# A change to a kernel

A Trainium2 kernel in Tile for eight cores. Each change is traced through the code before it is run; then its result is given, and at the end why.

## The inputs

From the reference program:

~~~python
kernel_name = 'mk_sandwich_d1_jaxref_r4_f4a655'
~~~

The reference program's inputs, by name, type and shape, before any split over the cores:

~~~text
L0_attn_x: bfloat16 [4, 1024, 256]
L0_attn_norm_w: bfloat16 [256]
L0_attn_in_proj_w: bfloat16 [256, 1024]
L0_attn_conv_w: bfloat16 [512, 1, 4]
L0_attn_dt_w: bfloat16 [512, 512]
L0_attn_dt_b: bfloat16 [512]
L0_attn_A_log: bfloat16 [512, 16]
L0_attn_B_w: bfloat16 [512, 16]
L0_attn_C_w: bfloat16 [512, 16]
L0_attn_D_skip: bfloat16 [512]
L0_attn_out_proj_w: bfloat16 [512, 256]
L0_ffn_gate_w: bfloat16 [256, 8]
L0_ffn_Wg: bfloat16 [8, 256, 704]
L0_ffn_Wu: bfloat16 [8, 256, 704]
L0_ffn_Wd: bfloat16 [8, 704, 256]
L0_ffn_Sg: bfloat16 [256, 352]
L0_ffn_Su: bfloat16 [256, 352]
L0_ffn_Sd: bfloat16 [352, 256]
~~~

## The kernel

This version passes the check below. Lines that stand in the diff are not repeated here, as marked.

~~~python
# ... lines 1 to 3 stand in the diff
from concourse.libnrt import (
    PhysicalAddress,
    TRN2_NUM_CORES_PER_NODE,
    get_dma_mask_from_physical,
    logical_to_physical_core_id,
)
from concourse.kernels.custom_comms.operand import DstId, remote_transfer
from concourse.masks import make_identity
F32, F16, BF = mybir.dt.float32, mybir.dt.float16, mybir.dt.bfloat16
ACT = mybir.ActivationFunctionType
# ... lines 14 to 24 stand in the diff
        "L0_attn_dt_w": (None, "hbm"),
        "L0_attn_dt_b": ("hbm",),
# ... lines 27 to 32 stand in the diff
    I = {k.replace("L0_attn_", "").replace("L0_ffn_", ""): v for k, v in ins.items()}
    out = outs[0]
    pid = Y.partition_id()
# ... lines 36 to 42 stand in the diff
        big = es.enter_context(tc.sbuf_pool(name="big", bufs=1))
        st = es.enter_context(tc.sbuf_pool(name="st", bufs=4))
        dr = es.enter_context(tc.tile_pool(name="dr", bufs=1, space=bass.MemoryType.DRAM))
        xin = cst.tile([128, 8, D], BF, name="xin")
# ... lines 47 to 242 stand in the diff
        G.memset(wd[64:128, :, 5, :], 0.0)
# ... lines 244 to 290 stand in the diff
            pdt = [pdn.tile([128, D], F32, name=f"pdn{t}") for t in range(4)]
            for e in list(range(NE)) + [NE]:
                nm = 6 if e < NE else 3
                if e < NE:
                    pcb = pf.tile([128, 512], F32, name="pu")
                    P.matmul(pcb[:], lhsT=sel[:, e, :], rhs=combT[:], start=True, stop=True)
                    xs = wk.tile([128, 2, 512], F16, name="xs")
                    V.tensor_tensor(out=xs[:], in0=zT[:], in1=pcb[:].unsqueeze(1).broadcast_to([128, 2, 512]), op=OP.mult)
                    W1, W2, W3 = wg[:, e], wu[:, e], wd[:, e]
                else:
                    xs = zT
                    W1, W2, W3 = sg[:], su[:], sd[:]
                hb = wk.tile([128, 6, 512], BF, name="hb")
                for m in range(nm):
                    pg = pf.tile([128, 512], F32, name="pg")
                    pu = pf.tile([128, 512], F32, name="pu")
                    for k in range(2):
                        P.matmul(pg[:], lhsT=W1[:, k, m * 128:(m + 1) * 128], rhs=zT[:, k, :], start=(k == 0), stop=(k == 1))
                    for k in range(2):
                        P.matmul(pu[:], lhsT=W2[:, k, m * 128:(m + 1) * 128], rhs=xs[:, k, :], start=(k == 0), stop=(k == 1))
                    sl = wk.tile([128, 512], F32, name="sl")
                    S.activation(out=sl[:], in_=pg[:], func=ACT.Silu)
                    V.tensor_tensor(out=hb[:, m, :], in0=sl[:], in1=pu[:], op=OP.mult)
# ... lines 314 to 330 stand in the diff
~~~

## The check

Each version is built for the chip and then run in the instruction-level simulator with its race detector on. The run must end, and the outputs must be finite and agree with the reference within bounds. A version can fail by a data race, a semaphore race, a deadlock, NaN or inf, wrong values, a read of memory that it has not written, or a refusal by the build. The simulator fills memory that was never written with NaN and refuses most reads of bytes that still belong to an earlier tile. Tile gives a tile its slot at its first write; tiles of one tag take their slots in the order in which the code first writes them, while other ready work may be reordered; a deadlock over slots is found when the kernel is built.

## Change 1, to the kernel above

~~~diff
--- before.py
+++ after.py
@@ -1,3 +1,4 @@
+import contextlib
 import concourse.bass as bass
 import concourse.tile as tile
 from concourse import mybir
@@ -14,11 +15,11 @@
 OP = mybir.AluOpType
 GROUPS = [list(range(8))]
 T, D, DI, NS, NE, IM, ISH = 1024, 256, 512, 16, 8, 704, 352
-TC = 256
-NCH = T // TC
-HC = TC // 2
+CHUNKS = [(0, 128), (128, 128), (256, 256), (512, 256), (768, 256)]
+TM = 256
+NCH = 4
+HC = 128
 PAD = 2
-L = TC + PAD
 def input_shard_spec():
     return {
         "L0_attn_x": (("core_a", "core_b"), None, None),
@@ -27,6 +28,9 @@
         "L0_attn_A_log": ("hbm", None),
         "L0_attn_D_skip": ("hbm",),
     }
+def core_at(arm, rank):
+    base = arm.logical - arm.logical % 8
+    return logical_to_physical_core_id((base + rank) % TRN2_NUM_CORES_PER_NODE, arm.node_id_4, trn_type="TRN2")
 def kernel(tc, ins, outs):
     nc = tc.nc
     V, S, G, P, Y = nc.vector, nc.scalar, nc.gpsimd, nc.tensor, nc.sync
@@ -36,7 +40,6 @@
     hh = Y.snap(pid % 2)
     own = Y.snap(hh * 256)
     oth = Y.snap(256 - hh * 256)
-    import contextlib
     es = contextlib.ExitStack()
     with es:
         cst = es.enter_context(tc.sbuf_pool(name="cst", bufs=1))
@@ -47,196 +50,336 @@
         xsrc = I["x"][0, :, :].rearrange("(n p) d -> p n d", p=128)
         win = cst.tile([128, 2, 1024], BF, name="win")
         wsrc = I["in_proj_w"][:, :].rearrange("(k p) m -> p k m", p=128)
-        Y.dma_start(out=xin[:, 0:2, :], in_=xsrc[:, 0:2, :])
-        for j, o in ((0, own), (1, oth)):
-            Y.dma_start(out=win[:, :, j * 256:(j + 1) * 256], in_=wsrc[:, :, bass.ds(o, 256)])
-            Y.dma_start(out=win[:, :, 512 + j * 256:512 + (j + 1) * 256], in_=wsrc[:, :, bass.ds(o + 512, 256)])
-        nw = cst.tile([128, 2], BF, name="nw")
-        S.dma_start(out=nw[:], in_=I["norm_w"][:].rearrange("(k p) -> p k", p=128), )
         cw = cst.tile([128, 4, 4], BF, name="cw")
         csrc = I["conv_w"][:, 0, :]
         wdt = cst.tile([128, 4, 256], BF, name="wdt")
         wbc = cst.tile([128, 4, 32], BF, name="wbc")
         wo = cst.tile([128, 4, 256], BF, name="wo")
-        for j, o in ((0, own), (1, oth)):
+        S.dma_start(out=xin[:, 0:1, :], in_=xsrc[:, 0:1, :])
+        HALF = ((0, own), (1, oth))
+        for j, o in HALF:
+            Y.dma_start(out=win[:, :, 512 + j * 256:512 + (j + 1) * 256], in_=wsrc[:, :, bass.ds(o + 512, 256)])
+            Y.dma_start(out=win[:, :, j * 256:(j + 1) * 256], in_=wsrc[:, :, bass.ds(o, 256)])
+            Y.dma_start(out=cw[:, 2 * j:2 * j + 2, :], in_=csrc[bass.ds(o, 256), :].rearrange("(k p) c -> p k c", p=128))
+        nw = cst.tile([128, 2], BF, name="nw")
+        S.dma_start(out=nw[:], in_=I["norm_w"][:].rearrange("(k p) -> p k", p=128))
+        S.dma_start(out=xin[:, 1:8, :], in_=xsrc[:, 1:8, :])
+        for j, o in HALF:
             sl = slice(2 * j, 2 * j + 2)
-            Y.dma_start(out=cw[:, sl, :], in_=csrc[bass.ds(o, 256), :].rearrange("(k p) c -> p k c", p=128))
-            Y.dma_start(out=wdt[:, sl, :], in_=I["dt_w"][bass.ds(o, 256), :].rearrange("(k p) c -> p k c", p=128))
             Y.dma_start(out=wbc[:, sl, 0:16], in_=I["B_w"][bass.ds(o, 256), :].rearrange("(k p) c -> p k c", p=128))
             Y.dma_start(out=wbc[:, sl, 16:32], in_=I["C_w"][bass.ds(o, 256), :].rearrange("(k p) c -> p k c", p=128))
+            Y.dma_start(out=wdt[:, sl, :], in_=I["dt_w"][bass.ds(o, 256), :].rearrange("(k p) c -> p k c", p=128))
         dtb = cst.tile([128, 2], BF, name="dtb")
         S.dma_start(out=dtb[:], in_=I["dt_b"][:].rearrange("(k p) -> p k", p=128))
         dsk = cst.tile([128, 2], BF, name="dsk")
         S.dma_start(out=dsk[:], in_=I["D_skip"][:].rearrange("(k p) -> p k", p=128))
         alog = cst.tile([128, 2, 16], BF, name="alog")
         S.dma_start(out=alog[:], in_=I["A_log"][:, :].rearrange("(k p) s -> p k s", p=128))
-        Y.dma_start(out=xin[:, 2:8, :], in_=xsrc[:, 2:8, :])
-        for j, o in ((0, own), (1, oth)):
-            Y.dma_start(out=wo[:, 2 * j:2 * j + 2, :], in_=I["out_proj_w"][bass.ds(o, 256), :].rearrange("(k p) c -> p k c", p=128))
-        gw = cst.tile([128, 2, 8], BF, name="gw")
-        S.dma_start(out=gw[:], in_=I["gate_w"][:, :].rearrange("(k p) e -> p k e", p=128))
-        xo = cst.tile([128, NCH, D], BF, name="xo")
-        Y.dma_start(out=xo[:], in_=I["x"][0, :, :].rearrange("(c hf p) d -> p hf c d", hf=2, p=128)[:, bass.ds(hh, 1), :, :].squeeze(1) if False else
-                    I["x"][0, :, :].rearrange("(c hf p) d -> hf p c d", hf=2, p=128)[bass.ds(hh, 1), :, :, :].rearrange("o p c d -> (o p) c d"))
         ident = cst.tile([128, 128], F16, name="ident")
         make_identity(nc, ident[:])
-        cwf = cst.tile([128, 4, 4], F32, name="cwf")
-        V.tensor_scalar(out=cwf[:], in0=cw[:], scalar1=0.5, scalar2=None, op0=OP.mult)
-        cdg = cst.tile([128, 4, 4, 128], F16, name="cdg")
-        for j in range(4):
-            for k in range(4):
-                V.tensor_scalar(out=cdg[:, j, k, :], in0=ident[:], scalar1=cwf[:, j, k:k + 1], scalar2=None, op0=OP.mult)
-        dskf = cst.tile([128, 2], F32, name="dskf")
-        V.tensor_copy(out=dskf[:], in_=dsk[:])
-        ddg = cst.tile([128, 2, 128], F16, name="ddg")
-        for j in range(2):
-            V.tensor_scalar(out=ddg[:, j, :], in0=ident[:], scalar1=dskf[:, j:j + 1], scalar2=None, op0=OP.mult)
-        nwf = cst.tile([128, 2], F32, name="nwf")
-        V.tensor_copy(out=nwf[:], in_=nw[:])
-        dtbf = cst.tile([128, 2], F32, name="dtbf")
-        V.tensor_copy(out=dtbf[:], in_=dtb[:])
         nhalf = cst.tile([128, 8], F32, name="nhalf")
         G.memset(nhalf[:], -0.5)
+        cwf = cst.tile([128, 4, 4], F32, name="cwf")
+        cdg = cst.tile([128, 4, 4, 128], F16, name="cdg")
+        dskf = cst.tile([128, 2], F32, name="dskf")
+        ddg = cst.tile([128, 2, 128], F16, name="ddg")
+        nwf = cst.tile([128, 2], F32, name="nwf")
+        dtbf = cst.tile([128, 2], F32, name="dtbf")
         Aneg = cst.tile([128, 2, 16], F32, name="Aneg")
-        S.activation(out=Aneg[:], in_=alog[:], func=ACT.Exp)
-        V.tensor_scalar(out=Aneg[:], in0=Aneg[:], scalar1=-1.0, scalar2=None, op0=OP.mult)
         wg = big.tile([128, NE, 2, 768], BF, name="wg")
         wu = big.tile([128, NE, 2, 768], BF, name="wu")
         sg = big.tile([128, 2, 384], BF, name="sg")
         su = big.tile([128, 2, 384], BF, name="su")
         sd = big.tile([128, 3, 256], BF, name="sd")
-        G.memset(wg[:, :, :, IM:], 0.0)
-        G.memset(wu[:, :, :, IM:], 0.0)
-        G.memset(sg[:, :, ISH:], 0.0)
-        G.memset(su[:, :, ISH:], 0.0)
-        G.memset(sd[96:128, 2, :], 0.0)
-        for e in range(NE):
-            Y.dma_start(out=wg[:, e, :, 0:IM], in_=I["Wg"][e].rearrange("(k p) i -> p k i", p=128))
-            Y.dma_start(out=wu[:, e, :, 0:IM], in_=I["Wu"][e].rearrange("(k p) i -> p k i", p=128))
-        Y.dma_start(out=sg[:, :, 0:ISH], in_=I["Sg"][:, :].rearrange("(k p) i -> p k i", p=128))
-        Y.dma_start(out=su[:, :, 0:ISH], in_=I["Su"][:, :].rearrange("(k p) i -> p k i", p=128))
-        Y.dma_start(out=sd[:, 0:2, :], in_=I["Sd"][0:256, :].rearrange("(k p) d -> p k d", p=128))
-        Y.dma_start(out=sd[0:96, 2, :], in_=I["Sd"][256:352, :])
+        gw = cst.tile([128, 2, 8], BF, name="gw")
+        xo = cst.tile([128, NCH, D], BF, name="xo")
+        def load_weights(part):
+            if part == 0:
+                for j, o in HALF:
+                    Y.dma_start(out=wo[:, 2 * j:2 * j + 2, :], in_=I["out_proj_w"][bass.ds(o, 256), :].rearrange("(k p) c -> p k c", p=128))
+                Y.dma_start(out=gw[:], in_=I["gate_w"][:, :].rearrange("(k p) e -> p k e", p=128))
+                Y.dma_start(out=xo[:], in_=I["x"][0, :, :].rearrange("(c hf p) d -> hf p c d", hf=2, p=128)[bass.ds(hh, 1), :, :, :].rearrange("o p c d -> (o p) c d"))
+                Y.dma_start(out=sg[:, :, 0:ISH], in_=I["Sg"][:, :].rearrange("(k p) i -> p k i", p=128))
+                Y.dma_start(out=su[:, :, 0:ISH], in_=I["Su"][:, :].rearrange("(k p) i -> p k i", p=128))
+                Y.dma_start(out=sd[:, 0:2, :], in_=I["Sd"][0:256, :].rearrange("(k p) d -> p k d", p=128))
+                Y.dma_start(out=sd[0:96, 2, :], in_=I["Sd"][256:352, :])
+            for e in range(2 * part, 2 * part + 2):
+                Y.dma_start(out=wg[:, e, :, 0:IM], in_=I["Wg"][e].rearrange("(k p) i -> p k i", p=128))
+                Y.dma_start(out=wu[:, e, :, 0:IM], in_=I["Wu"][e].rearrange("(k p) i -> p k i", p=128))
         ybuf = big.tile([128, 2, NCH, 2, HC], F16, name="ybuf")
         yrecv = big.tile([128, NCH, 2, HC], F16, name="yrecv")
+        yown = big.tile([128, NCH, 2, HC], F16, name="yown")
+        zT = big.tile([128, 2, 512], F16, name="zT")
+        x1 = big.tile([128, NCH, D], F32, name="x1")
+        combT = big.tile([8, 512], F16, name="combT")
+        fin = big.tile([128, NCH, D], BF, name="fin")
+        hv = V.snap(V.partition_id() % 2)
         def rstd_of(var_ap, eps, n, tag, mul=1.0):
-            r = st.tile([128, n], F32, name=tag)
+            r = st.tile([128, n], F32, name=tag + str(n))
             V.tensor_scalar(out=r[:], in0=var_ap, scalar1=mul, scalar2=eps, op0=OP.mult, op1=OP.add)
             G.tensor_tensor(out=r[:], in0=r[:], in1=nhalf[:, 0:n], op=OP.pow)
             return r
-        def ln_stats(src, tag):
-            s6 = st.tile([128, 6], F32, name="s6" + tag)
-            mv = st.tile([128, 2], F32, name="mv" + tag)
-            V.bn_stats(out=s6[:], in_=src)
-            V.bn_aggr(out=mv[:], in_=s6[:])
+        def stats(srcs, tag):
+            n = len(srcs)
+            mv = st.tile([128, n, 2], F32, name=f"mv{tag}{n}")
+            for i, s in enumerate(srcs):
+                s6 = st.tile([128, 6], F32, name="s6" + tag)
+                V.bn_stats(out=s6[:], in_=s)
+                V.bn_aggr(out=mv[:, i, :], in_=s6[:])
             return mv
-        hprev = [None, None]
+        def neg_mean_r(mv, r, n, tag):
+            m = st.tile([128, n], F32, name=f"nm{tag}{n}")
+            V.scalar_tensor_tensor(out=m[:], in0=mv[:, :, 0], scalar=-1.0, in1=r[:], op0=OP.mult, op1=OP.mult)
+            return m
+        def pair_exchange(c0, c1, name):
+            dst = yrecv[:, c0:c1].rearrange("p c j t -> p (c j t)")
+            with tc.collective(replica_groups=GROUPS, shared_outs=[dst], sems=1, stream=name) as tcc:
+                for arm in tc.SwitchCoreId([mybir.EngineType.Pool], n=4 * TRN2_NUM_CORES_PER_NODE):
+                    rank = arm.logical % 8
+                    ph = core_at(arm, rank ^ 1)
+                    pa = PhysicalAddress.from_phys(ph)
+                    mask = get_dma_mask_from_physical(arm.pa.phys, ph)
+                    src = ybuf[:, (rank ^ 1) % 2, c0:c1].rearrange("p c j t -> p (c j t)")
+                    tcc.remote_dma_fused([remote_transfer(dst_ids=[DstId(rid=pa.rid, pnc=pa.pnc)], dma_engine_mask=mask,
+                                                          remote_sem=tcc.sems[0].sem, src=src, dst=dst)])
+                    tcc.wait_inc(tcc.sems[0], bin(mask).count("1"), acquire=[dst])
+            w = (c1 - c0) * 256
+            V.tensor_copy(out=yown[:, c0:c1].rearrange("p c j t -> p (c j t)"),
+                          in_=ybuf[:].rearrange("p q c j t -> p (q c j t)")[:, bass.ds(hv * 1024 + c0 * 256, w)])
         with tc.sbuf_pool(name="ph", bufs=1) as ph, tc.psum_pool(name="pm", bufs=2) as pm, tc.psum_pool(name="pt", bufs=2) as pt, tc.psum_pool(name="py", bufs=1) as py, tc.sbuf_pool(name="wk1", bufs=2) as wk:
+            xnT = ph.tile([128, 2, T], F16, name="xnT")
             xi = ph.tile([128, 4, 4 + T], F16, name="xi")
-            xc = ph.tile([128, 4, T], F16, name="xc")
             V.memset(xi[:, :, 0:4], 0.0)
-            abuf = [ph.tile([128, NS, L], F16, name=f"a{j}") for j in range(2)]
-            bbuf = [ph.tile([128, NS, L], F16, name=f"b{j}") for j in range(2)]
-            for j in range(2):
-                G.memset(abuf[j][:, :, 0:PAD], 0.0)
-                G.memset(bbuf[j][:, :, 0:PAD], 0.0)
-            def prelude(c):
-                xnT = wk.tile([128, 2, TC], F16, name="xnT")
-                ptr = pt.tile([128, 2, TC], F16, name="ptr")
-                for t in range(TC // 128):
-                    x_t = xin[:, c * (TC // 128) + t, :]
-                    mv = ln_stats(x_t, "p")
-                    r2 = rstd_of(mv[:, 1:2], 1e-11, 1, "rp", mul=1.0 + 1e-6)
+            abuf = [ph.tile([128, NS * (TM + PAD)], F16, name=f"a{j}") for j in range(2)]
+            bbuf = [ph.tile([128, NS * (TM + PAD)], F16, name=f"b{j}") for j in range(2)]
+            hlast = [ph.tile([128, NS, 1], F16, name=f"hl{j}") for j in range(2)]
+            def view(buf, n):
+                return buf[:, 0:NS * (n + PAD)].rearrange("p (s t) -> p s t", s=NS)
+            def set_pads(j, n, e):
+                e.memset(view(abuf[j], n)[:, :, 0:PAD], 0.0)
+                e.memset(view(bbuf[j], n)[:, :, 0:PAD], 0.0)
+            def norm_tiles(lo, hi):
+                mv = stats([xin[:, t, :] for t in range(lo, hi)], "p")
+                r2 = rstd_of(mv[:, :, 1], 1e-11, hi - lo, "rp", mul=1.0 + 1e-6)
+                return mv, r2
+            def xn_tiles(lo, hi, base, mv, r2):
+                n = hi - lo
+                ptr = pt.tile([128, 2, n * 128], F16, name="ptr")
+                for t in range(lo, hi):
                     xn = wk.tile([128, D], F16, name="xn")
-                    V.tensor_scalar(out=xn[:], in0=x_t, scalar1=mv[:, 0:1], scalar2=r2[:], op0=OP.subtract, op1=OP.mult)
-                    for k in range(2):
-                        P.transpose(ptr[:, k, t * 128:(t + 1) * 128], xn[:, k * 128:(k + 1) * 128], ident[:])
+                    V.tensor_scalar(out=xn[:], in0=xin[:, t, :], scalar1=mv[:, t - base, 0:1], scalar2=r2[:, t - base:t - base + 1], op0=OP.subtract, op1=OP.mult)
+                    for k in range(2):
+                        P.transpose(ptr[:, k, (t - lo) * 128:(t - lo + 1) * 128], xn[:, k * 128:(k + 1) * 128], ident[:])
                 for k in range(2):
-                    S.activation(out=xnT[:, k, :], in_=ptr[:, k, :], func=ACT.Copy, scale=nwf[:, k:k + 1])
-                c0 = c * TC
+                    S.activation(out=xnT[:, k, lo * 128:hi * 128], in_=ptr[:, k, :], func=ACT.Copy, scale=nwf[:, k:k + 1])
+            state = {}
+            def stage_b(i):
+                t0, n = CHUNKS[i]
                 for j in range(4):
-                    px = pm.tile([128, TC], F32, name="px")
-                    pg = pm.tile([128, TC], F32, name="pg")
-                    for k in range(2):
-                        P.matmul(px[:], lhsT=win[:, k, j * 128:(j + 1) * 128], rhs=xnT[:, k, :], start=(k == 0), stop=(k == 1))
-                    for k in range(2):
-                        P.matmul(pg[:], lhsT=win[:, k, 512 + j * 128:512 + (j + 1) * 128], rhs=xnT[:, k, :], start=(k == 0), stop=(k == 1))
-                    th = wk.tile([128, TC], F32, name="th")
-                    S.activation(out=th[:], in_=pg[:], func=ACT.Tanh, scale=0.5)
-                    sg_ = wk.tile([128, TC], F32, name="sgate")
-                    V.scalar_tensor_tensor(out=sg_[:], in0=th[:], scalar=1.0, in1=pg[:], op0=OP.add, op1=OP.mult)
-                    V.tensor_tensor(out=xi[:, j, 4 + c0:4 + c0 + TC], in0=sg_[:], in1=px[:], op=OP.mult)
+                    px = pm.tile([128, n], F32, name="px")
+                    pg = pm.tile([128, n], F32, name="pg")
+                    for k in range(2):
+                        P.matmul(pg[:], lhsT=win[:, k, 512 + j * 128:512 + (j + 1) * 128], rhs=xnT[:, k, t0:t0 + n], start=(k == 0), stop=(k == 1))
+                    for k in range(2):
+                        P.matmul(px[:], lhsT=win[:, k, j * 128:(j + 1) * 128], rhs=xnT[:, k, t0:t0 + n], start=(k == 0), stop=(k == 1))
+                    sg_ = wk.tile([128, n], F32, name="sgate")
+                    S.activation(out=sg_[:], in_=pg[:], func=ACT.Silu)
+                    V.tensor_tensor(out=xi[:, j, 4 + t0:4 + t0 + n], in0=sg_[:], in1=px[:], op=OP.mult)
+            def stage_c(i):
+                t0, n = CHUNKS[i]
+                xc = wk.tile([128, 4, n], F16, name="xc")
                 for j in range(4):
-                    pc = pm.tile([128, TC], F32, name="px")
+                    pc = pm.tile([128, n], F32, name="px")
                     for k in range(4):
-                        P.matmul(pc[:], lhsT=cdg[:, j, k, :], rhs=xi[:, j, c0 + 1 + k:c0 + 1 + k + TC], start=(k == 0), stop=(k == 3))
-                    S.activation(out=xc[:, j, c0:c0 + TC], in_=pc[:], func=ACT.Copy)
-                pb = pm.tile([32, TC], F32, name="pg")
+                        P.matmul(pc[:], lhsT=cdg[:, j, k, :], rhs=xi[:, j, t0 + 1 + k:t0 + 1 + k + n], start=(k == 0), stop=(k == 3))
+                    S.activation(out=xc[:, j, :], in_=pc[:], func=ACT.Copy)
+                pb = pm.tile([32, n], F32, name="pg")
                 for k in range(4):
-                    P.matmul(pb[:], lhsT=wbc[:, k, :], rhs=xc[:, k, c0:c0 + TC], start=(k == 0), stop=(k == 3))
-                bc = wk.tile([32, TC], F16, name="bc")
+                    P.matmul(pb[:], lhsT=wbc[:, k, :], rhs=xc[:, k, :], start=(k == 0), stop=(k == 3))
+                bc = wk.tile([32, n], F16, name="bc")
                 S.activation(out=bc[:], in_=pb[:], func=ACT.Copy)
-                bcd = dr.tile([32, TC], F16, name=f"bcd{c}")
+                bcd = dr.tile([32, n], F16, name=f"bcd{i}")
                 Y.dma_start(out=bcd[:], in_=bc[:])
-                bcb = wk.tile([128, 32, TC], F16, name="bcb")
+                bcb = wk.tile([128, 32, n], F16, name="bcb")
                 for q in range(2):
                     Y.dma_start(out=bcb[:, q * 16:(q + 1) * 16, :], in_=bcd[q * 16:(q + 1) * 16, :].partition_broadcast(128))
-                dts, us = [], []
+                dts = []
                 for j in range(2):
-                    pd = pm.tile([128, TC], F32, name="pg")
+                    pd = pm.tile([128, n], F32, name="pg")
                     for k in range(4):
-                        P.matmul(pd[:], lhsT=wdt[:, k, j * 128:(j + 1) * 128], rhs=xc[:, k, c0:c0 + TC], start=(k == 0), stop=(k == 3))
-                    dt = wk.tile([128, TC], F32, name=f"dt{j}")
+                        P.matmul(pd[:], lhsT=wdt[:, k, j * 128:(j + 1) * 128], rhs=xc[:, k, :], start=(k == 0), stop=(k == 3))
+                    dt = wk.tile([128, n], F32, name=f"dt{j}")
                     S.activation(out=dt[:], in_=pd[:], func=ACT.Softplus, bias=dtbf[:, j:j + 1])
-                    u = wk.tile([128, TC], F16, name=f"u{j}")
-                    V.tensor_tensor(out=u[:], in0=dt[:], in1=xc[:, j, c0:c0 + TC], op=OP.mult)
                     dts.append(dt)
-                    us.append(u)
-                return dts, us, bcb
-            def scan(c, pre):
-                dts, us, bcb = pre
-                c0 = c * TC
+                us = [wk.tile([128, n], F16, name=f"u{j}") for j in range(2)]
+                state[i] = (xc, bcb, dts, us)
+            def stage_u(i):
+                xc, bcb, dts, us = state[i]
                 for j in range(2):
-                    a, b = abuf[j], bbuf[j]
-                    for s in range(NS):
-                        S.activation(out=a[:, s, PAD:], in_=dts[j][:], func=ACT.Exp, scale=Aneg[:, j, s:s + 1])
-                    for e, lo, hi in ((V, 0, 16),):
-                        e.tensor_tensor(out=b[:, lo:hi, PAD:], in0=us[j][:].unsqueeze(1).broadcast_to([128, hi - lo, TC]), in1=bcb[:, lo:hi, :], op=OP.mult)
-                    if c > 0:
-                        V.tensor_copy(out=b[:, :, PAD - 1:PAD], in_=hprev[j][:, :, L - 1:L])
-                    h = b
-                    V.tensor_tensor_scan(out=h[:].rearrange("p s t -> p (s t)"), data0=a[:].rearrange("p s t -> p (s t)"),
-                                         data1=b[:].rearrange("p s t -> p (s t)"), initial=0.0, op0=OP.mult, op1=OP.add)
-                    hprev[j] = h
-                    ch = wk.tile([128, NS, TC], F16, name="ch")
-                    for e, lo, hi in ((V, 0, 8), (G, 8, 16)):
-                        e.tensor_tensor(out=ch[:, lo:hi, :], in0=h[:, lo:hi, PAD:], in1=bcb[:, 16 + lo:16 + hi, :], op=OP.mult)
-                    pyt = py.tile([128, TC], F32, name=f"py{j}")
-                    P.matmul(pyt[:], lhsT=ddg[:, j, :], rhs=xc[:, j, c0:c0 + TC], start=True, stop=False)
-                    for s in range(NS):
-                        P.matmul(pyt[:], lhsT=ident[:], rhs=ch[:, s, :], start=False, stop=(s == NS - 1))
-                    S.activation(out=ybuf[:, :, c, j, :], in_=pyt[:].rearrange("p (q t) -> p q t", q=2), func=ACT.Copy)
-            pre = prelude(0)
-            for c in range(NCH):
-                nxt = prelude(c + 1) if c + 1 < NCH else None
-                scan(c, pre)
-                pre = nxt
-        def pair_exchange(dst, src_of):
-            with tc.collective(replica_groups=GROUPS, shared_outs=[dst], sems=1, stream='pair') as tcc:
-                for arm in tc.SwitchCoreId([mybir.EngineType.Pool], n=4 * TRN2_NUM_CORES_PER_NODE):
-                    rank = arm.logical % 8
-                    peer_l = arm.logical - rank + (rank ^ 1)
-                    ph = logical_to_physical_core_id(peer_l % TRN2_NUM_CORES_PER_NODE, arm.node_id_4, trn_type="TRN2")
-                    pa = PhysicalAddress.from_phys(ph)
-                    mask = get_dma_mask_from_physical(arm.pa.phys, ph)
-                    tcc.remote_dma_fused([remote_transfer(dst_ids=[DstId(rid=pa.rid, pnc=pa.pnc)], dma_engine_mask=mask,
-                                                          remote_sem=tcc.sems[0].sem, src=src_of(rank ^ 1), dst=dst)])
-                    tcc.wait_inc(tcc.sems[0], bin(mask).count("1"), acquire=[dst])
-        pair_exchange(yrecv[:].rearrange("p c j t -> p (c j t)"), lambda q: ybuf[:, q % 2].rearrange("p c j t -> p (c j t)"))
-        pidv = V.partition_id()
-        hv = V.snap(pidv % 2)
-        yown = big.tile([128, NCH, 2, HC], F16, name="yown")
-        V.tensor_copy(out=yown[:].rearrange("p c j t -> p (c j t)"), in_=ybuf[:].rearrange("p q c j t -> p (q c j t)")[:, bass.ds(hv * 1024, 1024)])
+                    V.tensor_tensor(out=us[j][:], in0=dts[j][:], in1=xc[:, j, :], op=OP.mult)
+            def exps(i, j):
+                n = CHUNKS[i][1]
+                a = view(abuf[j], n)
+                for s in range(NS):
+                    S.activation(out=a[:, s, PAD:], in_=state[i][2][j][:], func=ACT.Exp, scale=Aneg[:, j, s:s + 1])
+            def bmul(i, j, vs=12):
+                n = CHUNKS[i][1]
+                if i == 0 or CHUNKS[i - 1][1] != n:
+                    set_pads(j, n, V)
+                xc, bcb, dts, us = state[i]
+                b = view(bbuf[j], n)
+                for e, lo, hi in ((V, 0, vs), (G, vs, NS)):
+                    if hi > lo:
+                        e.tensor_tensor(out=b[:, lo:hi, PAD:], in0=us[j][:].unsqueeze(1).broadcast_to([128, hi - lo, n]), in1=bcb[:, lo:hi, :], op=OP.mult)
+                if i > 0:
+                    V.tensor_copy(out=b[:, :, PAD - 1:PAD], in_=hlast[j][:])
+            def scan(i, j, half):
+                n = CHUNKS[i][1]
+                w = 8 * (n + PAD)
+                sl = slice(half * w, (half + 1) * w)
+                V.tensor_tensor_scan(out=bbuf[j][:, sl], data0=abuf[j][:, sl], data1=bbuf[j][:, sl], initial=0.0, op0=OP.mult, op1=OP.add)
+                if i + 1 < len(CHUNKS):
+                    V.tensor_copy(out=hlast[j][:, half * 8:half * 8 + 8, :], in_=view(bbuf[j], n)[:, half * 8:half * 8 + 8, n + PAD - 1:n + PAD])
+            chs = {}
+            def cmul(i, j, half, gs):
+                n = CHUNKS[i][1]
+                bcb = state[i][1]
+                h = view(bbuf[j], n)
+                ch = wk.tile([128, 8, n], F16, name=f"ch{half}")
+                for e, lo, hi in ((G, 0, gs), (V, gs, 8)):
+                    if hi > lo:
+                        s0, s1 = half * 8 + lo, half * 8 + hi
+                        e.tensor_tensor(out=ch[:, lo:hi, :], in0=h[:, s0:s1, PAD:], in1=bcb[:, 16 + s0:16 + s1, :], op=OP.mult)
+                chs[i, j, half] = ch
+            def ysum(i, j):
+                t0, n = CHUNKS[i]
+                pyt = py.tile([128, n], F32, name=f"py{j}")
+                P.matmul(pyt[:], lhsT=ddg[:, j, :], rhs=state[i][0][:, j, :], start=True, stop=False)
+                for s in range(NS):
+                    P.matmul(pyt[:], lhsT=ident[:], rhs=chs[i, j, s // 8][:, s % 8, :], start=False, stop=(s == NS - 1))
+                for q in range(n // 128):
+                    t = t0 + q * 128
+                    S.activation(out=ybuf[:, (t // 128) % 2, t // 256, j, :], in_=pyt[:, q * 128:(q + 1) * 128], func=ACT.Copy)
+            def gate1(cs):
+                ps = []
+                for i, c in enumerate(cs):
+                    ptile = pm.tile([128, D], F32, name="px" if i % 2 else "pg")
+                    for k in range(4):
+                        src = yown if k < 2 else yrecv
+                        P.matmul(ptile[:], lhsT=src[:, c, k % 2, :], rhs=wo[:, k, :], start=(k == 0), stop=(k == 3))
+                    ps.append(ptile)
+                n = len(cs)
+                mv = stats([p[:] for p in ps], "o")
+                r = rstd_of(mv[:, :, 1], 1e-5, n, "ro")
+                nm = neg_mean_r(mv, r, n, "o")
+                for i, c in enumerate(cs):
+                    S.activation(out=x1[:, c, :], in_=ps[i][:], func=ACT.Identity, scale=r[:, i:i + 1], bias=nm[:, i:i + 1])
+                V.tensor_tensor(out=x1[:, cs[0]:cs[0] + n, :], in0=x1[:, cs[0]:cs[0] + n, :], in1=xo[:, cs[0]:cs[0] + n, :], op=OP.add)
+                mv = stats([x1[:, c, :] for c in cs], "z")
+                r = rstd_of(mv[:, :, 1], 1e-5, n, "rz")
+                return mv, r
+            def gate2(cs, mv, r):
+                n = len(cs)
+                nm = neg_mean_r(mv, r, n, "z")
+                pl = pm.tile([128, n, 8], F32, name="px")
+                m8 = st.tile([128, n, 8], F32, name=f"m8{n}")
+                for i, c in enumerate(cs):
+                    z = wk.tile([128, D], F16, name="z")
+                    S.activation(out=z[:], in_=x1[:, c, :], func=ACT.Identity, scale=r[:, i:i + 1], bias=nm[:, i:i + 1])
+                    pz = pt.tile([128, 2, 128], F16, name="ptr")
+                    for k in range(2):
+                        P.transpose(pz[:, k, :], z[:, k * 128:(k + 1) * 128], ident[:])
+                    V.tensor_copy(out=zT[:, :, c * 128:(c + 1) * 128], in_=pz[:])
+                    for k in range(2):
+                        P.matmul(pl[:, i, :], lhsT=zT[:, k, c * 128:(c + 1) * 128], rhs=gw[:, k, :], start=(k == 0), stop=(k == 1))
+                for i in range(n):
+                    V.max(out=m8[:, i, :], in_=pl[:, i, :])
+                lg = st.tile([128, n, 8], F32, name=f"lg{n}")
+                msk = st.tile([128, n, 8], F32, name=f"msk{n}")
+                V.tensor_tensor(out=lg[:], in0=pl[:], in1=m8[:, :, 0:1].broadcast_to([128, n, 8]), op=OP.subtract)
+                S.activation(out=lg[:], in_=lg[:], func=ACT.Exp)
+                V.tensor_tensor(out=msk[:], in0=pl[:], in1=m8[:, :, 1:2].broadcast_to([128, n, 8]), op=OP.is_ge)
+                V.tensor_tensor(out=lg[:], in0=lg[:], in1=msk[:], op=OP.mult)
+                den = st.tile([128, n, 1], F32, name=f"den{n}")
+                V.tensor_reduce(out=den[:], in_=lg[:], axis=mybir.AxisListType.X, op=OP.add)
+                V.reciprocal(out=den[:], in_=den[:])
+                comb = st.tile([128, n, 8], F16, name=f"comb{n}")
+                V.tensor_tensor(out=comb[:], in0=lg[:], in1=den[:].broadcast_to([128, n, 8]), op=OP.mult)
+                pcT = pt.tile([8, n * 128], F16, name="ptr")
+                for i in range(n):
+                    P.transpose(pcT[:, i * 128:(i + 1) * 128], comb[:, i, :], ident[:])
+                S.activation(out=combT[:, cs[0] * 128:(cs[0] + n) * 128], in_=pcT[:], func=ACT.Copy)
+            mv0, r0 = norm_tiles(0, 1)
+            V.tensor_copy(out=nwf[:], in_=nw[:])
+            xn_tiles(0, 1, 0, mv0, r0)
+            V.tensor_copy(out=cwf[:], in_=cw[:])
+            for j in range(4):
+                for k in range(4):
+                    if j < 2:
+                        S.activation(out=cdg[:, j, k, :], in_=ident[:], func=ACT.Copy, scale=cwf[:, j, k:k + 1])
+                    else:
+                        V.tensor_scalar(out=cdg[:, j, k, :], in0=ident[:], scalar1=cwf[:, j, k:k + 1], scalar2=None, op0=OP.mult)
+            stage_b(0)
+            mv1, r1 = norm_tiles(1, 8)
+            xn_tiles(1, 2, 1, mv1, r1)
+            V.tensor_copy(out=dtbf[:], in_=dtb[:])
+            V.tensor_copy(out=dskf[:], in_=dsk[:])
+            for j in range(2):
+                V.tensor_scalar(out=ddg[:, j, :], in0=ident[:], scalar1=dskf[:, j:j + 1], scalar2=None, op0=OP.mult)
+            S.activation(out=Aneg[:], in_=alog[:], func=ACT.Exp)
+            V.tensor_scalar(out=Aneg[:], in0=Aneg[:], scalar1=-1.0, scalar2=None, op0=OP.mult)
+            stage_b(1)
+            stage_c(0)
+            load_weights(0)
+            stage_u(0)
+            for t in (2, 4, 6):
+                xn_tiles(t, t + 2, 1, mv1, r1)
+            G.memset(wg[:, :, :, IM:], 0.0)
+            G.memset(wu[:, :, :, IM:], 0.0)
+            G.memset(sg[:, :, ISH:], 0.0)
+            G.memset(su[:, :, ISH:], 0.0)
+            G.memset(sd[96:128, 2, :], 0.0)
+            exps(0, 0)
+            bmul(0, 0, 16)
+            last = len(CHUNKS) - 1
+            for i in range(len(CHUNKS)):
+                exps(i, 1)
+                scan(i, 0, 0)
+                scan(i, 0, 1)
+                bmul(i, 1)
+                if 0 < i + 1 <= last and i + 1 != 1:
+                    stage_b(i + 1)
+                if i > 0:
+                    ysum(i - 1, 1)
+                if i < last:
+                    cmul(i, 0, 0, 8)
+                    cmul(i, 0, 1, 8)
+                    scan(i, 1, 0)
+                    stage_c(i + 1)
+                    if i + 1 < 4:
+                        load_weights(i + 1)
+                    stage_u(i + 1)
+                    exps(i + 1, 0)
+                    ysum(i, 0)
+                    scan(i, 1, 1)
+                    bmul(i + 1, 0)
+                    cmul(i, 1, 0, 8)
+                    cmul(i, 1, 1, 8)
+                else:
+                    pair_exchange(0, 3, "pairA")
+                    cmul(i, 0, 0, 8)
+                    cmul(i, 0, 1, 0)
+                    mvz, rz = gate1([0, 1, 2])
+                    scan(i, 1, 0)
+                    ysum(i, 0)
+                    gate2([0, 1, 2], mvz, rz)
+                    cmul(i, 1, 0, 8)
+                    scan(i, 1, 1)
+                    cmul(i, 1, 1, 2)
+                    ysum(i, 1)
+            pair_exchange(3, 4, "pairB")
+            mvz, rz = gate1([3])
+            gate2([3], mvz, rz)
         wk = es.enter_context(tc.sbuf_pool(name="wk2", bufs=2))
         wdp = es.enter_context(tc.sbuf_pool(name="wdp", bufs=1))
         wd = wdp.tile([128, NE, 6, 256], BF, name="wd")
@@ -244,47 +387,6 @@
         for e in range(NE):
             Y.dma_start(out=wd[:, e, 0:5, :], in_=I["Wd"][e, 0:640, :].rearrange("(k p) d -> p k d", p=128))
             Y.dma_start(out=wd[0:64, e, 5, :], in_=I["Wd"][e, 640:704, :])
-        zT = big.tile([128, 2, 512], F16, name="zT")
-        x1 = big.tile([128, NCH, D], F32, name="x1")
-        combT = big.tile([8, 512], F16, name="combT")
-        fin = big.tile([128, NCH, D], BF, name="fin")
-        with tc.psum_pool(name="po", bufs=2) as po:
-            for c in range(NCH):
-                ptile = po.tile([128, D], F32, name="pout")
-                for k in range(4):
-                    src = yown if k < 2 else yrecv
-                    P.matmul(ptile[:], lhsT=src[:, c, k % 2, :], rhs=wo[:, k, :], start=(k == 0), stop=(k == 3))
-                mv = ln_stats(ptile[:], "o")
-                r = rstd_of(mv[:, 1:2], 1e-5, 1, "ro")
-                V.tensor_scalar(out=x1[:, c, :], in0=ptile[:], scalar1=mv[:, 0:1], scalar2=r[:], op0=OP.subtract, op1=OP.mult)
-                V.tensor_tensor(out=x1[:, c, :], in0=x1[:, c, :], in1=xo[:, c, :], op=OP.add)
-                mv = ln_stats(x1[:, c, :], "z")
-                r = rstd_of(mv[:, 1:2], 1e-5, 1, "rz")
-                z = wk.tile([128, D], F16, name="z")
-                V.tensor_scalar(out=z[:], in0=x1[:, c, :], scalar1=mv[:, 0:1], scalar2=r[:], op0=OP.subtract, op1=OP.mult)
-                pz = po.tile([128, 2, 128], F16, name="pz")
-                for k in range(2):
-                    P.transpose(pz[:, k, :], z[:, k * 128:(k + 1) * 128], ident[:])
-                S.activation(out=zT[:, :, c * 128:(c + 1) * 128], in_=pz[:], func=ACT.Copy)
-                pl = po.tile([128, 8], F32, name="pl")
-                for k in range(2):
-                    P.matmul(pl[:], lhsT=zT[:, k, c * 128:(c + 1) * 128], rhs=gw[:, k, :], start=(k == 0), stop=(k == 1))
-                m8 = st.tile([128, 8], F32, name="m8")
-                lg = st.tile([128, 8], F32, name="lg")
-                V.tensor_copy(out=lg[:], in_=pl[:])
-                V.max(out=m8[:], in_=lg[:])
-                msk = st.tile([128, 8], F32, name="msk")
-                V.tensor_scalar(out=msk[:], in0=lg[:], scalar1=m8[:, 1:2], scalar2=None, op0=OP.is_ge)
-                V.tensor_scalar(out=lg[:], in0=lg[:], scalar1=m8[:, 0:1], scalar2=None, op0=OP.subtract)
-                S.activation(out=lg[:], in_=lg[:], func=ACT.Exp)
-                den = st.tile([128, 1], F32, name="den")
-                V.scalar_tensor_tensor(out=lg[:], in0=lg[:], scalar=1.0, in1=msk[:], op0=OP.mult, op1=OP.mult, accum_out=den[:])
-                V.reciprocal(out=den[:], in_=den[:])
-                comb = st.tile([128, 8], F16, name="comb")
-                V.tensor_scalar(out=comb[:], in0=lg[:], scalar1=den[:], scalar2=None, op0=OP.mult)
-                pcT = po.tile([8, 128], F16, name="pl")
-                P.transpose(pcT[:], comb[:], ident[:])
-                S.activation(out=combT[:, c * 128:(c + 1) * 128], in_=pcT[:], func=ACT.Copy)
         sel = cst.tile([8, 8, 128], F16, name="sel")
         V.tensor_copy(out=sel[:], in_=ident[0:8, 0:8].unsqueeze(2).broadcast_to([8, 8, 128]))
         with tc.psum_pool(name="pf", bufs=2) as pf, tc.psum_pool(name="pd", bufs=1) as pdn:
@@ -314,17 +416,28 @@
                 for m in range(nm):
                     for t in range(4):
                         P.matmul(pdt[t][:], lhsT=hb[:, m, t * 128:(t + 1) * 128], rhs=W3[:, m, :], start=(e == 0 and m == 0), stop=(e == NE and m == nm - 1))
+            mv = stats([p[:] for p in pdt], "f")
+            r = rstd_of(mv[:, :, 1], 1e-5, 4, "rf")
+            nm = neg_mean_r(mv, r, 4, "f")
+            every = wk.tile([128, 8, NCH, D], BF, name="every")
             for c in range(4):
-                mv = ln_stats(pdt[c][:], "f")
-                r = rstd_of(mv[:, 1:2], 1e-5, 1, "rf")
                 f = wk.tile([128, D], F32, name="f")
-                V.tensor_scalar(out=f[:], in0=pdt[c][:], scalar1=mv[:, 0:1], scalar2=r[:], op0=OP.subtract, op1=OP.mult)
+                S.activation(out=f[:], in_=pdt[c][:], func=ACT.Identity, scale=r[:, c:c + 1], bias=nm[:, c:c + 1])
                 V.tensor_tensor(out=fin[:, c, :], in0=f[:], in1=x1[:, c, :], op=OP.add)
-        every = wk.tile([128, 8, NCH * D], BF, name="every")
-        mine = fin[:].rearrange("p c d -> p (c d)")
-        with tc.collective(replica_groups=GROUPS, shared_outs=[every[:]], sems=1, stream='fin') as cc:
-            inc = cc.remote_dma_broadcast_einops(every[:], mine, remote_sem=cc.sems[0], repeat="R p f -> S p R f")
-            cc.wait_inc(cc.sems[0], inc, acquire=[every[:]])
+        with tc.collective(replica_groups=GROUPS, shared_outs=[every[:]], sems=1, stream="fin") as cc:
+            for arm in tc.SwitchCoreId([mybir.EngineType.Pool], n=4 * TRN2_NUM_CORES_PER_NODE):
+                rank = arm.logical % 8
+                p0 = core_at(arm, 0)
+                if rank == 0:
+                    cc.wait_entry_barrier(synchronizes=[every[:]])
+                    inc = sum(bin(get_dma_mask_from_physical(core_at(arm, q), p0)).count("1") for q in range(1, 8))
+                    cc.wait_inc(cc.sems[0], inc, acquire=[every[:]])
+                else:
+                    pa = PhysicalAddress.from_phys(p0)
+                    cc.remote_dma_fused([remote_transfer(dst_ids=[DstId(rid=pa.rid, pnc=pa.pnc)], dma_engine_mask=get_dma_mask_from_physical(arm.pa.phys, p0),
+                                                         remote_sem=cc.sems[0].sem, src=fin[:].rearrange("p c d -> p (c d)"), dst=every[:, rank].rearrange("p c d -> p (c d)"))])
         ov = out[:, :, :].rearrange("b (c hf p) d -> p b hf c d", hf=2, p=128)
-        for r in range(8):
-            Y.dma_start(out=ov[:, r // 2, r % 2], in_=every[:, r, :].rearrange("p (c d) -> p c d", c=NCH))
+        with tc.If(pid == 0):
+            Y.dma_start(out=ov[:, 0, 0], in_=fin[:])
+            for r in range(1, 8):
+                Y.dma_start(out=ov[:, r // 2, r % 2], in_=every[:, r])
~~~

### Trace

1. Hunks in diff order.
 - Constants: five chunks (0,128), (128,128), (256,256), (512,256), (768,256); `NCH = 4`, `HC = 128`; `L` and `TC` go.
 - `core_at(arm, rank)` is new.
 - Loads are reordered. `load_weights(part)` spreads `wo`, `gw`, `xo`, the shared weights and `wg`/`wu`.
 - `yown`, `zT`, `x1`, `combT`, `fin` move up in `big`.
 - Helpers `stats`, `neg_mean_r`, and `pair_exchange(c0, c1, name)` with streams pairA and pairB.
 - Phase one is split into stage_b/c/u, exps, bmul, scan, cmul, ysum, gate1, gate2. New buffers are `hlast`, `xnT` in `ph`, and tags ch0/ch1.
 - The old gate block and its `po` pool are removed.
 - The final broadcast becomes a gather to rank 0, with the output under `tc.If(pid == 0)`.

2. SBUF in bytes per partition, rounded to 32.
 - `cst`: xin, win, cdg 12288; wdt, wo, xo, sel 8192; wbc, ident, ddg, Aneg 1152; small tiles 416; total 22048.
 - `big`: 49152 + 4608 + ybuf 4096 + yrecv, yown, zT 6144 + x1 4096 + combT 1024 + fin 2048 = 71168.
 - `st`: tags sum to 1312, times four slots, 5248.
 - `ph`: 4096 + 8224 + 33024 + 64 = 45408.
 - `wk1`: xn 512, sgate 1024, xc 2048, bc 512, bcb 16384, dt 2048, u 1024, ch 8192, z 512 = 32256, doubled 64512.
 - The sum is 208384. The Trainium skill's SBUF page gives about 208 KiB usable, so about 4,400 remain. The same sum before the change is 208320, so growth is 64 bytes. The second phase is smaller: `wk2` 55296 plus `wd` 24576 replace `ph` and `wk1`.

3. PSUM. px and pg take 4 banks, ptr 2, py0 and py1 2: eight exactly. `gate1([0,1,2])` holds pg, px, pg together, within two slots per tag, and all are read by the x1 activations before `pl` takes a px slot. No stage_b or stage_c is emitted between them. This fits.

4. Does moving from tanh to Silu keep the scale? The old `(tanh(x/2)+1)*x` is twice silu, cancelled by `scalar1=0.5` on `cwf`. The new line is `func=ACT.Silu` with `tensor_copy(out=cwf, in_=cw)`. The factors agree.

5. Norm indices. `norm_tiles(1, 8)` gives n=7; `xn_tiles(1, 2, 1, ...)` reads column 0, and tile 7 reads column 6. `nhalf` has 8 columns. `nwf` is written before the first `xn_tiles`. stage_b(0) and (1) read xnT 0:256, written by tiles 0 and 1; stage_b(2) runs at i=1, after tiles 2 to 7. The conv at chunk 1, k=0, reads xi from column 129, and token t sits at 4+t, so it starts at token 125. Tap 3 starts at token 128. Correct.

6. Scan pads. Would the change of row length from 130 to 258 leave stale pads? At i=2, `CHUNKS[i - 1][1] != n` calls `set_pads`, which zeroes columns 0 and 1 of every 258-wide row in a and b. `exps` writes only `PAD:`, so their order is immaterial. Every cell scanned is therefore new. The a pads stay 0 for i=3 and 4; pad 0 of b stays 0 since a=0 and b=0 there; pad 1 takes the carry. The half split starts at row 8 with initial 0, and the row's own pads restart it.

7. Is `bbuf[j]`, a single buffer, overwritten before its readers or its carry are done?
 - For j=0, `cmul(i,0,0)` and `cmul(i,0,1)` are emitted before `bmul(i+1,0)`.
 - For j=1, `cmul(i,1,*)` ends iteration i and `bmul(i+1,1)` comes in the next.
 - `hlast[j]` takes both halves inside `scan` before the matching bmul reads it. At i=3 the copy still happens; at i=4 it is skipped and unread.
 - `exps(i+1,0)` follows both halves of `scan(i,0)`, and `exps(i+1,1)` follows `scan(i,1,1)`.
 The question closes on emission order, which Tile turns into waits.

8. Slots of two-deep tags. ch0 is written in order (0,0), (0,1), (1,0), and so on by chunk and j. `cmul(1,0,0)` reuses the slot of (0,0), released by `ysum(0,0)` in iteration 0. `cmul(1,1,0)` reuses (0,1), released by `ysum(0,1)` early in iteration 1. In the last trip (4,0) reuses (3,0) and (4,1) reuses (3,1), both summed earlier. xc, bcb and dt of chunk i+1 reuse i-1: `ysum(i - 1, 1)` precedes `stage_c(i + 1)`, and the others' last reads are in iteration i-1. u0/u1 are first written in stage_u, in order. No slot cycle appears.

9. ysum destination. Chunk 0 writes ybuf [q0,c0], chunk 1 [q1,c0], chunk 2 [q0,c1] and [q1,c1], chunk 4 c=3. pairA is emitted after `ysum(3,1)`, so c 0 to 2 hold both j. The source `ybuf[:, (rank ^ 1) % 2, 0:3]` is 768 contiguous elements. `yown` reads at hv*1024 for 768; pairB at hv*1024+768 for 256, at most 2048. Later writes to c=3 do not touch the bytes sent by pairA. Each pair stream has its own semaphore and its wait equals the mask count.

10. Could the Pool wait in pairA block a peer? The peer's send needs its earlier chunks. `cmul(4,0,0)`, which is wholly on G, comes after it and feeds only later sums, so no cycle arises between the two cores.

11. gate2. Each `pl[:, i, :]` group finishes both k before the next start. The PSUM page says first_mm clears bits and not data, so earlier logits survive. Each V operation that reads `pl` takes one PSUM input, `pl`, with m8 in SBUF, and writes fp32 in SBUF. Second-maximum compare, exp, mask, fp32 sum and reciprocal repeat the old arithmetic. pcT is 768 bytes of F16 in one bank, of even length. combT and zT are complete for 0:384, then 384:512. No GpSimd operand is in PSUM. `neg_mean_r` gives -mean*r, so Identity yields (p-mean)*r.

12. Final gather. Ranks 1 to 7 send fin to `every[:, rank]` on core 0; rank 0 waits for the sum of the seven masks, formed by the same function with the same endpoints. A total wait is not met by a subset. `every[:, 0]` is never written, but it is never read either: slot 0 of the output comes from `fin`, and the loop is `range(1, 8)`. Could a send land while core 0 still uses those bytes? `shared_outs=[every[:]]` declares them and rank 0 calls `wait_entry_barrier`; the senders use `remote_dma_fused` as pairA does. Its barrier internals are not printed.

13. Only core 0 now writes `out`; the other cores leave it unwritten. No printed line says whether the check reads the outputs of cores 1 to 7. The printed code gives core 0 all eight slices, so its own output is complete. The condition uses `pid`, a Y value, and the block contains only Y instructions.

14. Leftovers. `ln_stats`, `TC`, `L` and `po` have no remaining reader in the printed lines. The rebinding of `nm` to a tile comes after its last use as a count. `wk` is rebound to wk2 after the last gate call.

15. Weighing. No fault is established. The riskiest access is core 0's read of `every[:, r]`, closed by `cc.wait_inc(cc.sems[0], inc, acquire=[every[:]])`. The remaining doubts are unprinted: the barrier inside uneven arms, and how outputs of cores 1 to 7 are judged. The forecast is a pass.

Verdict before the run: it passes the check (chance of passing: 75 in 100).

### Result

The version passed the check.

## Why change 1 passed

A near version read memory that it had not written, or went out of bounds:

~~~text
concourse.bass_interp.WorkerFailure: Worker process crashed during simulation: 2 (exit code 1)
Worker 2 raised RuntimeError: Attempt to read data for sbuf tensor every_4209 (id: 253) accessed memory that's potentially conflicting with
- a1_184 (line 153, id: 42)
~~~

From that version to this one:

~~~diff
--- before.py
+++ after.py
@@ -438,5 +438,6 @@
                                                          remote_sem=cc.sems[0].sem, src=fin[:].rearrange("p c d -> p (c d)"), dst=every[:, rank].rearrange("p c d -> p (c d)"))])
         ov = out[:, :, :].rearrange("b (c hf p) d -> p b hf c d", hf=2, p=128)
-        Y.dma_start(out=ov[:, 0, 0], in_=fin[:])
-        for r in range(1, 8):
-            Y.dma_start(out=ov[:, r // 2, r % 2], in_=every[:, r])
+        with tc.If(pid == 0):
+            Y.dma_start(out=ov[:, 0, 0], in_=fin[:])
+            for r in range(1, 8):
+                Y.dma_start(out=ov[:, r // 2, r % 2], in_=every[:, r])
~~~

The place most easily broken is the output write on the seven cores that receive nothing. In the final collective only the `rank == 0` arm declares `cc.wait_inc(cc.sems[0], inc, acquire=[every[:]])`; the other arms only send `fin` to core 0. On cores 1 to 7 no instruction writes `every` and no peer sends into it, so its bytes there still belong to earlier tiles of phase one.

The line that keeps this right is `with tc.If(pid == 0):`. It holds every read of `every` to the core that was sent slices 1 to 7, and whose reads wait for that count. Slot 0, which nobody sends, is not read: `ov[:, 0, 0]` comes from `fin` and the loop is `range(1, 8)`.

The near version ran the same loop on every core. Worker 2 then read `every_4209`, and the simulator refused because the bytes conflict with `a1_184`, the tile `abuf[1]` named `a1` in the closed `ph` pool. The message gives only the worker number, but the repair leaves the reads of core 0 as they were and passes, so worker 2 was a rank other than 0. The rule, that most reads of bytes still belonging to an earlier tile are refused, comes from the check and the message.

On a chip. No chip run of this version is shown, and a pass in the simulator leaves that open.

The trace in hindsight. The forecast was right. Step 12 with step 13 decided it: a count on core 0 only, slot 0 unread, and the output under `pid == 0`. They did not say that on cores 1 to 7 `every` still holds old tiles, which is what the guard prevents.

Step 10 is false in "Could the Pool wait in pairA block a peer?": by default `wait_inc` executes nothing and holds no engine; later accesses to `dst` wait.

Step 2 holds: with the old `st` at 2176, `ph` at 49440 and `wk1` at 63488 beside the same `cst` and `big`, the sum before the change is 208320, so the growth is 64 bytes. The build accepted the space.

The result settles the barrier in one arm and the unwritten outputs of cores 1 to 7. Steps 12 and 13 left these open.

To carry over. When an all-core broadcast becomes a gather to one core, check that every later read of the receive buffer runs only on that core, reads only the slots that were sent, and follows the count declared there.
